# Gated pairwise-score mixing followed by a ternary-weight gated feed-forward block

A Trainium2 kernel in raw Bass, and a series of changes to it. Each change is traced through the code, then its result is given.

The kernel handles 16 tiles of 128 rows on hand-synchronised engine queues. Before the main loop it computes the two terms of the pairwise scores by matmul, quantises and transposes `w1` and `w2`, rounds `w3` for a transpose inside pass 0, and carries the first tiles part of the way. In pass t of the main loop the tensor engine computes, where those tiles exist, gate products for tile t + 3, up products for tile t and the last product of tile t - 1. The scalar engine applies activations and evacuates transposes from PSUM, the vector engine forms hidden values, scales and outputs, gpsimd normalises and rounds, and sync loads and stores. Counting semaphores order every reuse of the rings `x_ring`, `xn_ring`, `xqT`, `h_ring` and `out_ring` and of the PSUM banks.

## The reference

~~~python
import numpy as np
import jax
import jax.numpy as jnp
def _softmax(x, axis=-1):
    return jax.nn.softmax(x, axis=axis)
def _gelu(x):
    return jax.nn.gelu(x, approximate=True)
def _silu(x):
    return jax.nn.silu(x)
def _sigmoid(x):
    return jax.nn.sigmoid(x)
def _layernorm(x, axis=-1, eps=1e-05):
    m = jnp.mean(x, axis=axis, keepdims=True)
    v = jnp.var(x, axis=axis, keepdims=True)
    return (x - m) / jnp.sqrt(v + eps)
def _scatter_add(tgt, idx, src, axis=0):
    return tgt.at[idx].add(src)
def _segment_sum(src, seg, n):
    return jax.ops.segment_sum(src, seg, n)
kernel_name = 'mk_flamingo_gated_d1_seqx_r4_f5d297'
def setup_inputs(seed: int=0):
    np.random.seed(seed)
    _w = jnp.asarray
    def _rec_inputs():
        import jax
        import jax.numpy as jnp
        _rk = jax.random.key(seed)
        x = 0.5 + 0.2887 * jax.random.normal(jax.random.fold_in(_rk, 1), (4, 512, 512), jnp.float32)
        _lenS = 512 - jax.random.randint(jax.random.fold_in(_rk, 7), (4,), 0, max(1, 512 // 4) + 1, jnp.int32)
        _lenS2 = 512 - jax.random.randint(jax.random.fold_in(_rk, 8), (4,), 0, max(1, 512 // 4) + 1, jnp.int32)
        _ctx_512P = jax.random.normal(jax.random.fold_in(_rk, 11), (4, 16, 128), jnp.float32)
        _ctx_512c = jax.random.dirichlet(jax.random.fold_in(_rk, 511), 0.3 * jnp.ones((16,), jnp.float32), (4, 512))
        _ctx_512t = jnp.einsum('bsk,bkd->bsd', _ctx_512c, _ctx_512P)
        _ctx_512t = _ctx_512t * jax.lax.rsqrt(jnp.mean(jnp.square(_ctx_512t)) + 1e-12) * 0.953939
        ctx_512 = 7.22013e-05 + 1.00017 * (_ctx_512t + 0.3 * jax.random.normal(jax.random.fold_in(_rk, 611), (4, 512, 128), jnp.float32))
        _g = jax.random.normal(jax.random.fold_in(_rk, 9001), (2, 1), jnp.float32)
        _g = jnp.sign(_g) * jnp.maximum(jnp.abs(_g), 1.0) + (_g == 0) * 1.0
        g_xattn = _g[0]
        g_ffn = _g[1]
        return (x, ctx_512, g_xattn, g_ffn)
    x, ctx_512, g_xattn, g_ffn = _rec_inputs()
    def _L0_xattn_setup():
        import jax, jax.numpy as jnp
        import numpy as np
        P_ASEM = 0.6
        key = jax.random.key(seed)
        k1, k2, k3 = jax.random.split(key, 3)
        B, N, D = (8, 512, 128)
        x = jax.random.normal(k1, (B, N, D), dtype=jnp.float32)
        adj = jax.random.uniform(k2, (B, N, N), dtype=jnp.float32)
        bound = 1.0 / np.sqrt(2 * D)
        W = jax.random.uniform(k3, (1, 2 * D), dtype=jnp.float32, minval=-bound, maxval=bound)
        b = jnp.zeros((1,), dtype=jnp.float32)
        return {'x': x, 'adj': adj, 'W': W, 'b': b}
    _L0_xattn_all = _L0_xattn_setup()
    _L0_xattn_in = {k: v for k, v in _L0_xattn_all.items() if k in ('W', 'b')}
    del _L0_xattn_all
    def _L0_ffn_setup():
        import jax, jax.numpy as jnp
        import numpy as np
        EPS = 1e-05
        def _rmsnorm(x, eps=1e-06):
            return x * jax.lax.rsqrt(jnp.mean(x * x, axis=-1, keepdims=True) + eps)
        def _act_quant(x):
            scale = 127.0 / jnp.clip(jnp.max(jnp.abs(x), axis=-1, keepdims=True), EPS)
            return jnp.clip(jnp.round(x * scale), -128, 127) / scale
        def _weight_quant(w):
            scale = 1.0 / jnp.clip(jnp.mean(jnp.abs(w)), EPS)
            return jnp.clip(jnp.round(w * scale), -1, 1) / scale
        def _ste(a, q):
            return a + jax.lax.stop_gradient(q - a)
        def _bitlinear(x, w):
            xn = _rmsnorm(x)
            xq = _ste(xn, _act_quant(xn))
            wq = _ste(w, _weight_quant(w))
            return jnp.einsum('bsd,hd->bsh', xq, wq)
        key = jax.random.key(seed)
        k_x, k1, k2, k3 = jax.random.split(key, 4)
        B, S, D, H = (4, 1024, 512, 1408)
        return {'x': jax.random.normal(k_x, (B, S, D), dtype=jnp.float32), 'w1': jax.random.normal(k1, (H, D), dtype=jnp.float32) * 0.02, 'w2': jax.random.normal(k2, (H, D), dtype=jnp.float32) * 0.02, 'w3': jax.random.normal(k3, (D, H), dtype=jnp.float32) * 0.02}
    _L0_ffn_all = _L0_ffn_setup()
    _L0_ffn_in = {k: v for k, v in _L0_ffn_all.items() if k in ('w1', 'w2', 'w3')}
    del _L0_ffn_all
    return {'x': x, 'ctx_512': ctx_512, 'g_xattn': g_xattn, 'g_ffn': g_ffn, 'L0_xattn_W': _L0_xattn_in['W'], 'L0_xattn_b': _L0_xattn_in['b'], 'L0_ffn_w1': _L0_ffn_in['w1'], 'L0_ffn_w2': _L0_ffn_in['w2'], 'L0_ffn_w3': _L0_ffn_in['w3']}
def reference(x, ctx_512, g_xattn, g_ffn, L0_xattn_W, L0_xattn_b, L0_ffn_w1, L0_ffn_w2, L0_ffn_w3):
    import jax
    import jax.numpy as jnp
    def _L0_xattn_ref(x, adj, W, b):
        import jax, jax.numpy as jnp
        import numpy as np
        P_ASEM = 0.6
        D = x.shape[-1]
        Wi = W[:, :D]
        Wj = W[:, D:]
        si = jnp.einsum('bnd,d->bn', x, Wi[0])
        sj = jnp.einsum('bnd,d->bn', x, Wj[0])
        xij = jax.nn.sigmoid(si[:, :, None] + sj[:, None, :] + b[0])
        return P_ASEM * xij + (1.0 - P_ASEM) * adj
    def _L0_ffn_ref(x, w1, w2, w3):
        import jax, jax.numpy as jnp
        import numpy as np
        EPS = 1e-05
        def _rmsnorm(x, eps=1e-06):
            return x * jax.lax.rsqrt(jnp.mean(x * x, axis=-1, keepdims=True) + eps)
        def _act_quant(x):
            scale = 127.0 / jnp.clip(jnp.max(jnp.abs(x), axis=-1, keepdims=True), EPS)
            return jnp.clip(jnp.round(x * scale), -128, 127) / scale
        def _weight_quant(w):
            scale = 1.0 / jnp.clip(jnp.mean(jnp.abs(w)), EPS)
            return jnp.clip(jnp.round(w * scale), -1, 1) / scale
        def _ste(a, q):
            return a + jax.lax.stop_gradient(q - a)
        def _bitlinear(x, w):
            xn = _rmsnorm(x)
            xq = _ste(xn, _act_quant(xn))
            wq = _ste(w, _weight_quant(w))
            return jnp.einsum('bsd,hd->bsh', xq, wq)
        gate = jax.nn.silu(_bitlinear(x, w1))
        up = _bitlinear(x, w2)
        return _bitlinear(gate * up, w3)
    x = x + jnp.tanh(g_xattn[0]) * _L0_xattn_ref(ctx_512, _layernorm(x, axis=-1), L0_xattn_W, L0_xattn_b)
    x = x + jnp.tanh(g_ffn[0]) * _L0_ffn_ref(_layernorm(x, axis=-1), L0_ffn_w1, L0_ffn_w2, L0_ffn_w3)
    return x
_drawn_inputs = setup_inputs
def setup_inputs(seed=0):
    import zlib
    import numpy as np
    out = dict(_drawn_inputs(seed))
    spreads = {}
    factors = {}
    for name, (base, spread) in spreads.items():
        noise = np.random.default_rng([zlib.crc32(name.encode()), seed]).standard_normal(out[name].shape)
        drawn = base * np.exp(spread * noise) if base else spread * noise
        out[name] = jnp.asarray(drawn.astype(out[name].dtype))
    for name, factor in factors.items():
        out[name] = (out[name] * factor).astype(out[name].dtype)
    return out
~~~

## The kernel

This version passes the check below.

~~~python
from contextlib import ExitStack
import concourse.bass as bass
from concourse import mybir
ALU = mybir.AluOpType
ACT = mybir.ActivationFunctionType
F32 = mybir.dt.float32
F16 = mybir.dt.float16
AX_X = mybir.AxisListType.X
P = 128
BANK = 512
LN_EPS = 1e-5
RMS_EPS = 1e-6
QUANT_EPS = 1e-5
QMAX = 127.0
OFFSET = 1536.0
ROUND = float(2 ** 23 + 0x406600)
PRE = 3
XQ = 6
AHEAD = 3
def flamingo_gated_ffn(nc, x, ctx_in, g_xattn, g_ffn, W, b, w1, w2, w3, out):
    B, N, D = x.shape
    DC = ctx_in.shape[2]
    H = w1.shape[0]
    T = B * N // P
    TB = N // P
    KD = D // P
    KH = H // P
    CHUNKS = [(c, min(c + BANK, H)) for c in range(0, H, BANK)]
    NC = len(CHUNKS)
    WCOUNT = float(H * D)
    x_t = x.rearrange("b (t p) d -> (b t) p d", p=P)
    out_t = out.rearrange("b (t p) d -> (b t) p d", p=P)
    ctx_t = ctx_in.rearrange("b (t p) d -> b p t d", p=P)
    w_t = [w1.rearrange("(t p) d -> p t d", p=P), w2.rearrange("(t p) d -> p t d", p=P),
           w3.rearrange("(t p) h -> p t h", p=P)]
    W_ROWS = [KH, KH, KD]
    PIECES = [[(0, 3), (3, 6), (6, 9), (9, 11)], [(0, 3), (3, 6), (6, 9), (9, 11)],
              [(0, 1), (1, 2), (2, 3), (3, 4)]]
    NP = 4
    GROUPS = [(j, min(j + 2, KH)) for j in range(0, KH, 2)]
    NG = len(GROUPS)
    HALVES = [(0, 8), (8, KH)]
    es = ExitStack()
    with es:
        def sb(name, shape, dt=F32):
            return es.enter_context(nc.sbuf_tensor(name, shape, dt))
        def sem(name):
            return es.enter_context(nc.semaphore(name))
        ident16 = sb("ident16", [P, P], F16)
        ident32 = sb("ident32", [P, P])
        ones = sb("ones", [P, P])
        minus_half = sb("minus_half", [P, 1])
        w_cols = sb("w_cols", [P, 2])
        wj_wide = sb("wj_wide", [P, P])
        b_col = sb("b_col", [P, 1])
        g_cols = sb("g_cols", [P, 2])
        t_cols = sb("t_cols", [P, 2])
        t03 = sb("t03", [P, 1])
        t04 = sb("t04", [P, 2])
        sj_wide = sb("sj_wide", [P, B, N])
        si_half = sb("si_half", [P, T])
        x_ring = sb("x_ring", [P, 4, D])
        th_ring = sb("th_ring", [P, 2, D])
        x1_all = sb("x1_all", [P, T, D])
        xn_ring = sb("xn_ring", [P, 4, D])
        xqT = sb("xqT", [P, XQ, KD, P], F16)
        raw_room = sb("raw_room", [P, KH * D])
        raw2 = sb("raw2", [P, KH * D])
        raw3 = sb("raw3", [P, KH * D])
        h_ring = raw_room[:, 0:3 * H].rearrange("p (s h) -> p s h", s=3)
        hqT = raw_room[:, 3 * H:4 * H].bitcast(F16).rearrange("p (s k t) -> p s k t", s=2, k=KH)
        raw = [raw_room[:, :].rearrange("p (t d) -> p t d", d=D), raw2[:, :].rearrange("p (t d) -> p t d", d=D),
               raw3[:, :].rearrange("p (t h) -> p t h", h=H)]
        raw_low = [raw_room[:, :].bitcast(F16).rearrange("p (t d u) -> p t d u", d=D, u=2)[:, :, :, 0],
                   raw2[:, :].bitcast(F16).rearrange("p (t d u) -> p t d u", d=D, u=2)[:, :, :, 0],
                   raw3[:, :].bitcast(F16).rearrange("p (t h u) -> p t h u", h=H, u=2)[:, :, :, 0]]
        wT = [sb("w1T", [P, KD, H], F16), sb("w2T", [P, KD, H], F16), sb("w3T", [P, KH, D], F16)]
        g_ring = sb("g_ring", [P, 4 * H])
        gate = g_ring[:, :].rearrange("p (s h) -> p s h", s=4)
        ctx_sb = raw3[:, 0:T * DC].rearrange("p (t d) -> p t d", d=DC)
        ctxT = raw3[:, T * DC:T * DC + B * N].rearrange("p (b n) -> p b n", b=B)
        junk = sb("junk", [P, 2, 3 * D], F16)
        junk_x = sb("junk_x", [P, 2, D], F16)
        out_ring = sb("out_ring", [P, 2, D])
        bn = sb("bn", [P, T, 6])
        ln1 = sb("ln1", [P, T, 2])
        ln1_ve = sb("ln1_ve", [P, T])
        ln1_r = sb("ln1_r", [P, T])
        ln1_nu = sb("ln1_nu", [P, T])
        slope = sb("slope", [P, T])
        icept = sb("icept", [P, T])
        x1_sum = sb("x1_sum", [P, T])
        x1_sq = sb("x1_sq", [P, T])
        x1_ve = sb("x1_ve", [P, T])
        rnorm = sb("rnorm", [P, T])
        neg_mean = sb("neg_mean", [P, T])
        x_max = sb("x_max", [P, T])
        x_step = sb("x_step", [P, T])
        x_scale = sb("x_scale", [P, T])
        deq = sb("deq", [P, T, 2])
        h_sq = sb("h_sq", [P, T])
        h_max = sb("h_max", [P, T])
        h_ms = sb("h_ms", [P, T])
        h_r = sb("h_r", [P, T])
        h_floor = sb("h_floor", [P, T])
        h_step = sb("h_step", [P, T])
        h_scale = sb("h_scale", [P, T])
        h_norm_step = sb("h_norm_step", [P, T])
        h_deq = sb("h_deq", [P, T])
        w_abs = sb("w_abs", [P, 3, NP])
        w_tot = sb("w_tot", [P, 3])
        w_step = sb("w_step", [P, 3])
        w_neg = sb("w_neg", [P, 3])
        w_scale = sb("w_scale", [P, 3])
        w3_deq = sb("w3_deq", [P, 1])
        ps = [es.enter_context(nc.psum_tensor(f"ps{i}", [P, BANK], F32)) for i in range(8)]
        ps_gate, ps_up, ps_tr, ps_x, ps_y = ps[0:2], ps[2:4], ps[4:6], ps[6], ps[7]
        ps_tr16 = [t[:, :].bitcast(F16) for t in ps_tr]
        ps_x16 = ps_x[:, :].bitcast(F16)
        w_cols_in = sem("w_cols_in")
        small_in = sem("small_in")
        ctx_ld = [sem(f"ctx_ld{i}") for i in range(B)]
        x_in = [sem(f"x_in{i}") for i in range(4)]
        w_in = [[sem(f"w_in{w}_{i}") for i in range(NP)] for w in range(3)]
        consts = sem("consts")
        gates_th = sem("gates_th")
        smalls_v = sem("smalls_v")
        smalls_p = sem("smalls_p")
        wj_ready = sem("wj_ready")
        t_ready = sem("t_ready")
        ctxT_ps = sem("ctxT_ps")
        ctxT_sb = sem("ctxT_sb")
        sj_ps = sem("sj_ps")
        sj_sb = sem("sj_sb")
        si_ps = sem("si_ps")
        si_sb = sem("si_sb")
        w_abs_done = sem("w_abs_done")
        w_sum_ps = sem("w_sum_ps")
        w_scaled = sem("w_scaled")
        w_clip = sem("w_clip")
        w_q = sem("w_q")
        wT_ps = sem("wT_ps")
        wT_sb = sem("wT_sb")
        stats1 = sem("stats1")
        affine_done = sem("affine_done")
        slopes = sem("slopes")
        tanh_done = sem("tanh_done")
        x1_done = sem("x1_done")
        x1_sq_done = sem("x1_sq_done")
        xn_done = sem("xn_done")
        x_scaled = sem("x_scaled")
        xq_done = sem("xq_done")
        xT_ps = sem("xT_ps")
        xT_sb = sem("xT_sb")
        deq_done = sem("deq_done")
        gate_ps = sem("gate_ps")
        silu_done = sem("silu_done")
        up_ps = sem("up_ps")
        h_done = sem("h_done")
        h_sq_done = sem("h_sq_done")
        h_maxed = sem("h_maxed")
        h_floored = sem("h_floored")
        h_scaled = sem("h_scaled")
        hq_done = sem("hq_done")
        h_deq_done = sem("h_deq_done")
        hT_ps = sem("hT_ps")
        hT_sb = sem("hT_sb")
        y_ps = sem("y_ps")
        out_done = sem("out_done")
        out_st = [sem(f"out_st{i}") for i in range(2)]
        block = es.enter_context(nc.Block())
        @block.sync
        def _(sp):
            def load_x(i):
                if i >= 4:
                    sp.wait_ge(x1_done, i - 3)
                sp.dma_start(x_ring[:, i % 4, :], x_t[i]).then_inc(x_in[i % 4], 16)
            def load_w(w):
                for k, (lo, hi) in enumerate(PIECES[w]):
                    sp.dma_start(raw[w][:, lo:hi, :], w_t[w][:, lo:hi, :]).then_inc(w_in[w][k], 16)
            def load_ctx(n):
                sp.dma_start(ctx_sb[:, n * TB:(n + 1) * TB, :], ctx_t[n]).then_inc(ctx_ld[n], 16)
            w_halves = W.rearrange("o (a d) -> a d o", a=2)
            sp.dma_start(w_cols[:, 0:1], w_halves[0]).then_inc(w_cols_in, 16)
            sp.dma_start(w_cols[:, 1:2], w_halves[1]).then_inc(w_cols_in, 16)
            load_ctx(0)
            sp.dma_start(g_cols[:, 0:1], g_xattn.rearrange("(o a) -> o a", o=1).broadcast_to([P, 1])).then_inc(small_in, 16)
            sp.dma_start(g_cols[:, 1:2], g_ffn.rearrange("(o a) -> o a", o=1).broadcast_to([P, 1])).then_inc(small_in, 16)
            sp.dma_start(b_col[:, :], b.rearrange("(o a) -> o a", o=1).broadcast_to([P, 1])).then_inc(small_in, 16)
            load_x(0)
            load_x(1)
            load_w(0)
            load_x(2)
            load_x(3)
            for n in range(1, B):
                load_ctx(n)
            load_w(1)
            load_x(4)
            load_x(5)
            sp.wait_ge(si_ps, 2)
            load_w(2)
            load_x(6)
            load_x(7)
            for t in range(T + 2):
                if t + 8 < T:
                    load_x(t + 8)
                if t >= 2:
                    sp.wait_ge(out_done, t - 1)
                    sp.dma_start(out_t[t - 2], out_ring[:, t % 2, :]).then_inc(out_st[t % 2], 16)
            for s in range(2):
                sp.wait_ge(out_st[s], 16 * (T // 2))
        @block.gpsimd
        def _(pool):
            g = nc.gpsimd
            chain = [0]
            def link(ins):
                chain[0] += 1
                ins.then_inc(smalls_p, 1)
                pool.wait_ge(smalls_p, chain[0])
            g.memset(ones[:, :], 1.0).then_inc(consts, 1)
            link(g.memset(ident32[:, :], 0.0))
            g.affine_select(out=ident32[:, :], in_=ident32[:, :], compare_op=ALU.not_equal, fill=1.0,
                            base=0, pattern=[[-1, P]], channel_multiplier=1).then_inc(consts, 1)
            link(g.memset(ident16[:, :], 0.0))
            g.affine_select(out=ident16[:, :], in_=ident16[:, :], compare_op=ALU.not_equal, fill=1.0,
                            base=0, pattern=[[-1, P]], channel_multiplier=1).then_inc(consts, 1)
            link(g.memset(minus_half[:, :], -0.5))
            def slope_x(i):
                c = slice(i, i + 1)
                pool.wait_ge(stats1, i + 1)
                link(g.tensor_scalar(ln1_ve[:, c], ln1[:, c, 1], LN_EPS, None, ALU.add))
                link(g.tensor_tensor(ln1_r[:, c], ln1_ve[:, c], minus_half[:, :], ALU.pow))
                if i == 0:
                    pool.wait_ge(t_ready, 1)
                link(g.tensor_scalar(ln1_nu[:, c], ln1_r[:, c], t04[:, 1:2], None, ALU.mult))
                g.tensor_scalar(slope[:, c], ln1_r[:, c], t04[:, 0:1], 1.0, ALU.mult, ALU.add).then_inc(slopes, 1)
                g.tensor_scalar(icept[:, c], ln1[:, c, 0], ln1_nu[:, c], t03[:, 0:1], ALU.mult,
                                ALU.add).then_inc(slopes, 1)
            def normalise_x1(i):
                c = slice(i, i + 1)
                pool.wait_ge(x1_done, i + 1)
                g.tensor_scalar(neg_mean[:, c], x1_sum[:, c], -1.0 / D, None, ALU.mult)
                pool.wait_ge(x1_sq_done, i + 1)
                link(g.tensor_scalar(x1_ve[:, c], x1_sq[:, c], (1.0 + RMS_EPS) / D ** 3, RMS_EPS * LN_EPS, ALU.mult, ALU.add))
                link(g.tensor_tensor(rnorm[:, c], x1_ve[:, c], minus_half[:, :], ALU.pow))
                if i >= 4:
                    pool.wait_ge(xT_ps, i - 3)
                g.tensor_scalar(xn_ring[:, i % 4, :], x1_all[:, i, :], neg_mean[:, c], rnorm[:, c],
                                ALU.add, ALU.mult).then_inc(xn_done, 1)
            def round_x(i):
                pool.wait_ge(x_scaled, i + 1)
                xs = xn_ring[:, i % 4, :]
                g.tensor_scalar(xs, xs, x_scale[:, i:i + 1], ROUND, ALU.mult, ALU.add).then_inc(xq_done, 1)
            def round_w(w):
                for n, (lo, hi) in enumerate(GROUPS if w < 2 else PIECES[w]):
                    pool.wait_ge(w_clip, w * NG + n + 1)
                    r = raw[w][:, lo:hi, :]
                    g.tensor_scalar(r, r, w_scale[:, w:w + 1], ROUND, ALU.mult, ALU.add).then_inc(w_q, 1)
            def floor_h(t):
                c = slice(t, t + 1)
                pool.wait_ge(h_sq_done, t + 1)
                link(g.tensor_scalar(h_ms[:, c], h_sq[:, c], 1.0 / H, RMS_EPS, ALU.mult, ALU.add))
                link(g.tensor_tensor(h_r[:, c], h_ms[:, c], minus_half[:, :], ALU.pow))
                g.tensor_scalar(h_floor[:, c], h_ms[:, c], h_r[:, c], QUANT_EPS / QMAX, ALU.mult,
                                ALU.mult).then_inc(h_floored, 1)
            def round_h(t):
                c = slice(t, t + 1)
                pool.wait_ge(h_scaled, t + 1)
                r = h_ring[:, t % 3, :]
                g.tensor_scalar(r, r, h_scale[:, c], ROUND, ALU.mult, ALU.add).then_inc(hq_done, 1)
                if t == 0:
                    pool.wait_ge(w_scaled, 3)
                g.tensor_scalar(h_deq[:, c], h_step[:, c], h_r[:, c], w3_deq[:, 0:1], ALU.mult,
                                ALU.mult).then_inc(h_deq_done, 1)
            for i in (0, 1):
                slope_x(i)
            for i in (0, 1):
                normalise_x1(i)
            for i in (0, 1):
                round_x(i)
            round_w(0)
            for i in (2, 3):
                slope_x(i)
            for i in (2, 3):
                normalise_x1(i)
            for i in (2, 3):
                round_x(i)
            slope_x(4)
            round_w(1)
            normalise_x1(4)
            slope_x(5)
            round_w(2)
            for t in range(T + 1):
                if t >= 1:
                    round_h(t - 1)
                if t + 4 < T:
                    round_x(t + 4)
                if t + 5 < T:
                    normalise_x1(t + 5)
                if t + 6 < T:
                    slope_x(t + 6)
                if t < T:
                    floor_h(t)
        @block.scalar
        def _(act):
            s = nc.scalar
            def evac_ctx(n):
                act.wait_ge(ctxT_ps, n + 1)
                s.activation(ctxT[:, n, :], ps_up[0][:, :], ACT.Copy).then_inc(ctxT_sb, 1)
                act.wait_ge(sj_ps, n + 1)
                s.activation(sj_wide[:, n, :], ps_up[1][:, :], ACT.Copy).then_inc(sj_sb, 1)
            def sum_w(w):
                for k, (lo, hi) in enumerate(PIECES[w]):
                    n = w * NP + k
                    if n >= 2:
                        act.wait_ge(w_abs_done, n - 1)
                    act.wait_ge(w_in[w][k], 16)
                    v = raw[w][:, lo:hi, :]
                    j = junk[:, n % 2, 0:(hi - lo) * v.shape[2]].rearrange("p (t d) -> p t d", t=hi - lo)
                    s.activation(j, v, ACT.Abs, accum_out=w_abs[:, w, k:k + 1]).then_inc(w_abs_done, 1)
            def evac_w(w):
                for n, (lo, hi) in enumerate(GROUPS):
                    k = w * NG + n
                    act.wait_ge(wT_ps, k + 1)
                    m = hi - lo
                    if w < 2:
                        dst = wT[w][:, :, lo * P:hi * P]
                        src = ps_tr16[k % 2][:, 0:m * KD * P].rearrange("p (k c) -> p k c", k=KD)
                    else:
                        dst = wT[2][:, lo:hi, :]
                        src = ps_tr16[k % 2][:, 0:m * D].rearrange("p (k c) -> p k c", k=m)
                    s.activation(dst, src, ACT.Copy, bias=-OFFSET).then_inc(wT_sb, 1)
            def score(i):
                if i >= 2:
                    act.wait_ge(x1_done, i - 1)
                if i % TB == 0:
                    act.wait_ge(sj_sb, i // TB + 1)
                if i == 0 or i == TB:
                    act.wait_ge(si_sb, i // TB + 1)
                s.activation(th_ring[:, i % 2, :], sj_wide[:, i // TB, :], ACT.Tanh, bias=si_half[:, i:i + 1],
                             scale=0.5).then_inc(tanh_done, 1)
            def affine_x(i):
                act.wait_ge(slopes, 2 * i + 2)
                xs = x_ring[:, i % 4, :]
                s.activation(xs, xs, ACT.Identity, bias=icept[:, i:i + 1], scale=slope[:, i:i + 1]).then_inc(affine_done, 1)
            def deviations(i):
                act.wait_ge(x1_done, i + 1)
                if i >= 2:
                    act.wait_ge(x1_sq_done, i - 1)
                s.activation(junk_x[:, i % 2, :], x1_all[:, i, :], ACT.Square, bias=x1_sum[:, i:i + 1],
                             scale=-float(D), accum_out=x1_sq[:, i:i + 1]).then_inc(x1_sq_done, 1)
            def evac_x(i):
                if i >= XQ:
                    act.wait_ge(up_ps, NC * (i - XQ + 1))
                act.wait_ge(xT_ps, i + 1)
                s.activation(xqT[:, i % XQ, :, :], ps_x16[:, 0:D].rearrange("p (k c) -> p k c", k=KD), ACT.Copy,
                             bias=-OFFSET).then_inc(xT_sb, 1)
            def silu(i, c):
                n = NC * i + c
                lo, hi = CHUNKS[c]
                if c == 0:
                    act.wait_ge(deq_done, min(i + 1, PRE) if i < PRE else i + 2)
                if i >= 4:
                    act.wait_ge(h_done, n - 4 * NC + 1)
                act.wait_ge(gate_ps, n + 1)
                s.activation(gate[:, i % 4, lo:hi], ps_gate[n % 2][:, 0:hi - lo], ACT.Silu,
                             scale=deq[:, i, 0:1]).then_inc(silu_done, 1)
            def square(t):
                act.wait_ge(h_done, NC * (t + 1))
                if t >= 2:
                    act.wait_ge(h_sq_done, t - 1)
                else:
                    act.wait_ge(w_abs_done, 3 * NP)
                s.activation(junk[:, t % 2, 0:H], h_ring[:, t % 3, :], ACT.Square,
                             accum_out=h_sq[:, t:t + 1]).then_inc(h_sq_done, 1)
            def evac_h(t):
                for m, (lo, hi) in enumerate(HALVES):
                    act.wait_ge(hT_ps, 2 * t + m + 1)
                    if m == 0 and t >= 2:
                        act.wait_ge(y_ps, t - 1)
                    s.activation(hqT[:, t % 2, lo:hi, :],
                                 ps_tr16[m][:, 0:(hi - lo) * P].rearrange("p (k c) -> p k c", k=hi - lo), ACT.Copy,
                                 bias=-OFFSET).then_inc(hT_sb, 1)
            act.wait_ge(consts, 1)
            s.activation(junk_x[:, 1, 0:1], ones[:, 0:1], ACT.Silu).then_inc(gates_th, 1)
            act.wait_ge(small_in, 48)
            act.wait_ge(gates_th, 1)
            s.activation(t_cols[:, :], g_cols[:, :], ACT.Tanh).then_inc(gates_th, 1)
            evac_ctx(0)
            score(0)
            score(1)
            affine_x(0)
            affine_x(1)
            deviations(0)
            deviations(1)
            sum_w(0)
            evac_x(0)
            evac_x(1)
            score(2)
            score(3)
            evac_w(0)
            affine_x(2)
            affine_x(3)
            for c in range(NC):
                silu(0, c)
            deviations(2)
            deviations(3)
            for c in range(NC):
                silu(1, c)
            sum_w(1)
            evac_ctx(1)
            evac_ctx(2)
            evac_ctx(3)
            evac_x(2)
            evac_x(3)
            for c in range(NC):
                silu(2, c)
            score(4)
            affine_x(4)
            evac_w(1)
            deviations(4)
            sum_w(2)
            score(5)
            for t in range(T):
                if t + 5 < T:
                    affine_x(t + 5)
                if t + AHEAD < T:
                    silu(t + AHEAD, 0)
                if t + 5 < T:
                    deviations(t + 5)
                if t + AHEAD < T:
                    silu(t + AHEAD, 1)
                if t >= 1:
                    evac_h(t - 1)
                if t + AHEAD < T:
                    silu(t + AHEAD, 2)
                square(t)
                if t + 4 < T:
                    evac_x(t + 4)
                if t + 6 < T:
                    score(t + 6)
                if t == 0:
                    evac_w(2)
            evac_h(T - 1)
        @block.vector
        def _(dve):
            v = nc.vector
            chain = [0]
            def link(ins):
                chain[0] += 1
                ins.then_inc(smalls_v, 1)
                dve.wait_ge(smalls_v, chain[0])
            def stats_x(i):
                dve.wait_ge(x_in[i % 4], 16 * (i // 4 + 1))
                link(v.bn_stats(bn[:, i, :], x_ring[:, i % 4, :]))
                v.bn_aggr(ln1[:, i, :], bn[:, i, :]).then_inc(stats1, 1)
            def make_x1(i):
                dve.wait_ge(affine_done, i + 1)
                dve.wait_ge(tanh_done, i + 1)
                v.scalar_tensor_tensor(out=x1_all[:, i, :], in0=th_ring[:, i % 2, :], scalar=t03[:, 0:1],
                                       in1=x_ring[:, i % 4, :], op0=ALU.mult, op1=ALU.add,
                                       accum_out=x1_sum[:, i:i + 1]).then_inc(x1_done, 1)
            def scale_x(i):
                c = slice(i, i + 1)
                dve.wait_ge(xn_done, i + 1)
                link(v.tensor_reduce(out=x_max[:, c], in_=xn_ring[:, i % 4, :], axis=AX_X, op=ALU.max,
                                     apply_absolute_value=True))
                link(v.tensor_scalar(x_step[:, c], x_max[:, c], 1.0 / QMAX, QUANT_EPS / QMAX, ALU.mult, ALU.max))
                v.reciprocal(x_scale[:, c], x_step[:, c]).then_inc(x_scaled, 1)
            def scale_w(w):
                dve.wait_ge(w_sum_ps, w + 1)
                link(v.reduce_sum(w_tot[:, w:w + 1], ps_y[:, w * NP:(w + 1) * NP], AX_X))
                link(v.tensor_scalar(w_step[:, w:w + 1], w_tot[:, w:w + 1], 1.0 / WCOUNT, QUANT_EPS, ALU.mult, ALU.max))
                if w == 2:
                    v.tensor_scalar(w3_deq[:, 0:1], w_step[:, 2:3], t_cols[:, 1:2], None, ALU.mult)
                v.reciprocal(w_scale[:, w:w + 1], w_step[:, w:w + 1])
                v.tensor_scalar(w_neg[:, w:w + 1], w_step[:, w:w + 1], -1.0, None, ALU.mult).then_inc(w_scaled, 1)
                dve.wait_ge(w_scaled, w + 1)
            def clip_w(w):
                for lo, hi in (GROUPS if w < 2 else PIECES[w]):
                    r = raw[w][:, lo:hi, :]
                    v.tensor_scalar(r, r, w_step[:, w:w + 1], w_neg[:, w:w + 1], ALU.min, ALU.max).then_inc(w_clip, 1)
            def dequant(i, lo, hi):
                v.tensor_scalar(deq[:, i, lo:hi], w_step[:, lo:hi], x_step[:, i:i + 1], None, ALU.mult).then_inc(deq_done, 1)
            def hidden(t, c):
                n = NC * t + c
                lo, hi = CHUNKS[c]
                if c == 0 and t >= 3:
                    dve.wait_ge(hT_ps, 2 * (t - 2))
                if c == 0:
                    dve.wait_ge(deq_done, max(t + 2, PRE + 1))
                dve.wait_ge(silu_done, n + 1)
                dve.wait_ge(up_ps, n + 1)
                v.scalar_tensor_tensor(out=h_ring[:, t % 3, lo:hi], in0=ps_up[n % 2][:, 0:hi - lo],
                                       scalar=deq[:, t, 1:2], in1=gate[:, t % 4, lo:hi], op0=ALU.mult,
                                       op1=ALU.mult).then_inc(h_done, 1)
            def max_h(t):
                c = slice(t, t + 1)
                dve.wait_ge(h_done, NC * (t + 1))
                v.tensor_reduce(out=h_max[:, c], in_=h_ring[:, t % 3, :], axis=AX_X, op=ALU.max,
                                apply_absolute_value=True).then_inc(h_maxed, 1)
            def scale_h(t):
                c = slice(t, t + 1)
                dve.wait_ge(h_maxed, t + 1)
                dve.wait_ge(h_floored, t + 1)
                link(v.tensor_scalar(h_step[:, c], h_max[:, c], 1.0 / QMAX, h_floor[:, c], ALU.mult, ALU.max))
                v.reciprocal(h_scale[:, c], h_step[:, c]).then_inc(h_scaled, 1)
            def finish(t):
                if t >= 2:
                    dve.wait_ge(out_st[t % 2], 16 * (t // 2))
                dve.wait_ge(h_deq_done, t + 1)
                dve.wait_ge(y_ps, t + 1)
                v.scalar_tensor_tensor(out=out_ring[:, t % 2, :], in0=ps_y[:, :], scalar=h_deq[:, t:t + 1],
                                       in1=x1_all[:, t, :], op0=ALU.mult, op1=ALU.add).then_inc(out_done, 1)
            dve.wait_ge(consts, 1)
            dve.wait_ge(w_cols_in, 32)
            v.tensor_scalar(wj_wide[:, :], ones[:, :], w_cols[:, 1:2], None, ALU.mult).then_inc(wj_ready, 1)
            dve.wait_ge(gates_th, 2)
            v.tensor_scalar(t03[:, :], t_cols[:, 0:1], 0.3, None, ALU.mult)
            v.tensor_scalar(t04[:, 0:1], t_cols[:, 0:1], 0.4, None, ALU.mult)
            v.tensor_scalar(t04[:, 1:2], t_cols[:, 0:1], -0.4, None, ALU.mult).then_inc(t_ready, 1)
            dve.wait_ge(t_ready, 1)
            stats_x(0)
            stats_x(1)
            dve.wait_ge(si_ps, 1)
            v.tensor_scalar(si_half[:, 0:TB], ps_y[:, 64:64 + TB], b_col[:, 0:1], 0.5, ALU.add, ALU.mult).then_inc(si_sb, 1)
            make_x1(0)
            make_x1(1)
            scale_x(0)
            scale_x(1)
            scale_w(0)
            clip_w(0)
            stats_x(2)
            stats_x(3)
            dve.wait_ge(x_scaled, 2)
            dequant(0, 0, 1)
            dequant(1, 0, 1)
            make_x1(2)
            make_x1(3)
            dve.wait_ge(si_ps, 2)
            v.tensor_scalar(si_half[:, TB:T], ps_y[:, 64 + TB:64 + T], b_col[:, 0:1], 0.5, ALU.add,
                            ALU.mult).then_inc(si_sb, 1)
            scale_x(2)
            scale_x(3)
            dve.wait_ge(x_scaled, 4)
            dequant(2, 0, 1)
            stats_x(4)
            scale_w(1)
            clip_w(1)
            v.tensor_scalar(deq[:, 0:PRE, 1], x_step[:, 0:PRE], w_step[:, 1:2], None, ALU.mult).then_inc(deq_done, 1)
            dequant(3, 0, 2)
            make_x1(4)
            stats_x(5)
            scale_x(4)
            dve.wait_ge(x_scaled, 5)
            dequant(4, 0, 2)
            scale_w(2)
            clip_w(2)
            for t in range(T):
                if t + 5 < T:
                    make_x1(t + 5)
                hidden(t, 0)
                if t + 6 < T:
                    stats_x(t + 6)
                hidden(t, 1)
                if t + 5 < T:
                    scale_x(t + 5)
                hidden(t, 2)
                if t + 5 < T:
                    dequant(t + 5, 0, 2)
                max_h(t)
                if t >= 1:
                    finish(t - 1)
                scale_h(t)
            finish(T - 1)
        @block.tensor
        def _(pe):
            m = nc.tensor
            def cross_scores(n):
                pe.wait_ge(ctx_ld[n], 16)
                if n >= 1:
                    pe.wait_ge(ctxT_sb, n)
                for k in range(TB):
                    last = m.transpose(ps_up[0][:, k * P:(k + 1) * P], ctx_sb[:, n * TB + k, :], ident32[:, :])
                last.then_inc(ctxT_ps, 1)
                pe.wait_ge(ctxT_sb, n + 1)
                if n >= 1:
                    pe.wait_ge(sj_sb, n)
                m.matmul(ps_up[1][:, :], wj_wide[:, :], ctxT[:, n, :], start=True, stop=True).then_inc(sj_ps, 1)
                for i in range(n * TB, (n + 1) * TB):
                    last = m.matmul(ps_y[:, 64 + i:65 + i], ctxT[:, n, (i % TB) * P:(i % TB + 1) * P],
                                    w_cols[:, 0:1], start=True, stop=True)
                return last
            def sum_w(w):
                pe.wait_ge(w_abs_done, NP * (w + 1))
                pe.wait_ge(si_sb, min(w + 1, 2))
                if w >= 1:
                    pe.wait_ge(w_scaled, w)
                m.matmul(ps_y[:, w * NP:(w + 1) * NP], ones[:, :], w_abs[:, w, :], start=True,
                         stop=True).then_inc(w_sum_ps, 1)
            def transpose_w(w):
                for n, (lo, hi) in enumerate(GROUPS):
                    k = w * NG + n
                    if k >= 2:
                        pe.wait_ge(wT_sb, k - 1)
                    pe.wait_ge(w_q, k + 1 if w < 2 else 2 * NG + NP)
                    at = 0
                    if w < 2:
                        blocks = [(t, d) for d in range(KD) for t in range(lo, hi)]
                    else:
                        blocks = [(t, j) for j in range(lo, hi) for t in range(KD)]
                    for t, d in blocks:
                        last = m.transpose(ps_tr16[k % 2][:, at:at + P], raw_low[w][:, t, d * P:(d + 1) * P], ident16[:, :])
                        at += P
                    last.then_inc(wT_ps, 1)
            xn_low = xn_ring[:, :, :].bitcast(F16).rearrange("p s (d u) -> p s d u", u=2)[:, :, :, 0]
            h_low = raw_room[:, 0:3 * H].bitcast(F16).rearrange("p (s h u) -> p s h u", s=3, u=2)[:, :, :, 0]
            def transpose_x(i):
                if i >= 1:
                    pe.wait_ge(xT_sb, i)
                pe.wait_ge(xq_done, i + 1)
                for k in range(KD):
                    last = m.transpose(ps_x16[:, k * P:(k + 1) * P], xn_low[:, i % 4, k * P:(k + 1) * P], ident16[:, :])
                last.then_inc(xT_ps, 1)
            def product(i, c, w, bank, free, done):
                n = NC * i + c
                lo, hi = CHUNKS[c]
                if n >= 2:
                    pe.wait_ge(free, n - 1)
                for k in range(KD):
                    last = m.matmul(bank[n % 2][:, 0:hi - lo], xqT[:, i % XQ, k, :], wT[w][:, k, lo:hi],
                                    start=(k == 0), stop=(k == KD - 1))
                last.then_inc(done, 1)
            def gate_product(i, c):
                if c == 0:
                    pe.wait_ge(xT_sb, i + 1)
                product(i, c, 0, ps_gate, silu_done, gate_ps)
            def up_product(i, c):
                product(i, c, 1, ps_up, h_done, up_ps)
            def transpose_h(t):
                pe.wait_ge(hq_done, t + 1)
                for n, (lo, hi) in enumerate(HALVES):
                    if t >= 1:
                        pe.wait_ge(hT_sb, 2 * t - 1 + n)
                    for k in range(lo, hi):
                        last = m.transpose(ps_tr16[n][:, (k - lo) * P:(k - lo + 1) * P],
                                           h_low[:, t % 3, k * P:(k + 1) * P], ident16[:, :])
                    last.then_inc(hT_ps, 1)
            def last_product(t):
                if t >= 1:
                    pe.wait_ge(out_done, t)
                for k in range(KH):
                    if k in (0, 8):
                        pe.wait_ge(hT_sb, 2 * t + 1 + k // 8)
                    last = m.matmul(ps_y[:, :], hqT[:, t % 2, k, :], wT[2][:, k, :], start=(k == 0), stop=(k == KH - 1))
                last.then_inc(y_ps, 1)
            pe.wait_ge(consts, 3)
            pe.wait_ge(wj_ready, 1)
            cross_scores(0).then_inc(si_ps, 1)
            transpose_x(0)
            transpose_x(1)
            sum_w(0)
            transpose_w(0)
            pe.wait_ge(wT_sb, NG)
            for i in (0, 1):
                for c in range(NC):
                    gate_product(i, c)
            pe.wait_ge(w_scaled, 1)
            for n in range(1, B):
                last = cross_scores(n)
            last.then_inc(si_ps, 1)
            transpose_x(2)
            transpose_x(3)
            for c in range(NC):
                gate_product(2, c)
            sum_w(1)
            transpose_w(1)
            sum_w(2)
            pe.wait_ge(wT_sb, 2 * NG)
            for t in range(T):
                for c in range(NC):
                    if c == 2 and t >= 1:
                        transpose_h(t - 1)
                    if t + AHEAD < T:
                        gate_product(t + AHEAD, c)
                    up_product(t, c)
                if t + 4 < T:
                    transpose_x(t + 4)
                if t == 0:
                    pe.wait_ge(w_scaled, 3)
                    transpose_w(2)
                    pe.wait_ge(wT_sb, 3 * NG)
                else:
                    last_product(t - 1)
            transpose_h(T - 1)
            last_product(T - 1)
_INS = ['x', 'ctx_512', 'g_xattn', 'g_ffn', 'L0_xattn_W', 'L0_xattn_b', 'L0_ffn_w1', 'L0_ffn_w2', 'L0_ffn_w3']
_OUTS = [((4, 512, 512), 'float32')]
def kernel(**inputs):
    import numpy as _np
    import concourse.bacc as _bacc
    from concourse import mybir as _mybir
    from concourse.bass_utils import run_bass_kernel_spmd as _run
    nc = _bacc.Bacc("TRN2", target_bir_lowering=False, num_devices=1)
    arrays, args = {}, []
    for name in _INS:
        a = _np.ascontiguousarray(inputs[name])
        arrays[f"in_{name}_dram"] = a
        args.append(nc.dram_tensor(f"in_{name}_dram", a.shape, _mybir.dt.from_np(a.dtype), kind="ExternalInput").ap())
    for i, (shape, dtype) in enumerate(_OUTS):
        dt = _mybir.dt.from_np(_np.dtype(dtype))
        args.append(nc.dram_tensor(f"out_{i}_dram", shape, dt, kind="ExternalOutput").ap())
    flamingo_gated_ffn(nc, *args)
    r = _run(nc, [arrays], core_ids=[0])
    return r.results[0]["out_0_dram"]
~~~

## The check

Each version is built for the chip and then run in the instruction-level simulator with its race detector on. The run must end, and the outputs must be finite and agree with the reference within bounds. A version can fail by a data race (a PSUM bank conflict among them), a semaphore race, a deadlock, NaN or inf, wrong values, a read of memory that it has not written, or a refusal by the build. The simulator fills memory that was never written with NaN and refuses most reads of bytes that still belong to an earlier tile.

## Change 1, to the kernel above

~~~diff
--- before.py
+++ after.py
@@ -557,6 +557,8 @@
             scale_w(2)
             clip_w(2)
             for t in range(T):
+                if t >= 2:
+                    finish(t - 2)
                 if t + 5 < T:
                     make_x1(t + 5)
                 hidden(t, 0)
~~~

The change adds a call of `finish(t - 2)` at the head of the vector engine's main loop and leaves the existing calls of `finish` in place. Two things are to be checked: whether each `out_done` count awaited by `last_product` and the output stores stands for the tile they assume, and whether `ps_y` holds the product of tile `t` whenever `finish(t)` reads it.

Each `finish` call adds one to `out_done`. Vector pass 1 runs `finish(0)` (count 1); pass 2 runs `finish(0)` again (2), then `finish(1)` (3). The store of tile 1 asks for count 2, which the repeated `finish(0)` supplies while `out_ring[:, 1, :]` is unwritten.

`ps_y` survives. `last_product(1)` follows `up_product(2, 2)`, whose `h_done` wait of 7 means `hidden(2, 0)`, queued behind the repeated `finish(0)`; the Trainium skill, "PSUM — Partial Sum Buffer", gives VectorE a strict FIFO.

The break is in the output slot. Count 1 releases the store of tile 0, a DMA that reads `out_ring[:, 0, :]` and raises `out_st[0]` to 16 when done. The repeated `finish(0)` writes that slot. Its waits, `h_deq_done` 1 and `y_ps` 1, were met at the first call, and `if t >= 2:` skips the `out_st` wait, so write and read are unordered. The rewritten values are identical, so this overlap breaks only the simulator's rule. The tile 1 miscount would harm a chip, but it needs the increment that this same write makes on completion.

Verdict: it fails with a data race.

Result: the version failed with a data race.

~~~text
RaceCondition: Single-core race (core 0)
WRITE(out_ring) without proper synchronization with prior op READ(out_ring) that updates out_st0 to 16, but this WRITE only waited on out_st0 >= 0. The prior op is SDMA packets on HWDGE queue of SP (qSPDynamicHW) engines 0,1,2,3,4,5,6,7,8,9,10,11,12,13,14,15 (#32 on engine 0).
Prior Instruction I-93 :  SP DMACopy wait:S[out_done]>=1 out=[dt.float32@out_0_dram_set:[[512, 128], [1, 512]]] in=[dt.float32@out_ring_set:[[1024, 128], [1, 512]]] queue=qSPDynamicHW mode=Copy oob_is_err=True cce_op=AluOpType.bypass single_packet=False ant_dge_precooked=True  update:S[out_st0]+=16
[cut]
~~~

## Change 2, to the kernel above

~~~diff
--- before.py
+++ after.py
@@ -39,6 +39,8 @@
     NP = 4
     GROUPS = [(j, min(j + 2, KH)) for j in range(0, KH, 2)]
     NG = len(GROUPS)
+    DVE_GROUPS = [3, 5]
+    POOL_GROUPS = [n for n in range(NG) if n not in DVE_GROUPS]
     HALVES = [(0, 8), (8, KH)]
     es = ExitStack()
     with es:
@@ -77,8 +79,10 @@
         wT = [sb("w1T", [P, KD, H], F16), sb("w2T", [P, KD, H], F16), sb("w3T", [P, KH, D], F16)]
         g_ring = sb("g_ring", [P, 4 * H])
         gate = g_ring[:, :].rearrange("p (s h) -> p s h", s=4)
-        ctx_sb = raw3[:, 0:T * DC].rearrange("p (t d) -> p t d", d=DC)
-        ctxT = raw3[:, T * DC:T * DC + B * N].rearrange("p (b n) -> p b n", b=B)
+        x1_rows = x1_all[:, :, :].rearrange("p t d -> p (t d)")
+        CTX_AT = T * D - T * DC - B * N
+        ctx_sb = x1_rows[:, CTX_AT:CTX_AT + T * DC].rearrange("p (t d) -> p t d", d=DC)
+        ctxT = x1_rows[:, CTX_AT + T * DC:T * D].rearrange("p (b n) -> p b n", b=B)
         junk = sb("junk", [P, 2, 3 * D], F16)
         junk_x = sb("junk_x", [P, 2, D], F16)
         out_ring = sb("out_ring", [P, 2, D])
~~~

The change moves `ctx_sb` and `ctxT` from `raw3` to the end of `x1_all` and defines two group lists. Two things are to be checked: whether the tiles `make_x1` writes before `cross_scores` has finished lie outside the columns from `CTX_AT` on, and whether the `si_ps` wait orders the last reads of `ctx_sb` and `ctxT` before `make_x1` writes those columns.

`x1_all` holds `T * D` = 8192 columns per partition, and `T * DC` and `B * N` are 2048 each, so `CTX_AT` is 4096. `ctx_sb` covers columns 4096 to 6143 and `ctxT` 6144 to 8191, which are tiles 8 to 15 of `x1_all`. `make_x1(i)` writes columns 512i to 512i + 511. Ahead of `dve.wait_ge(si_ps, 2)` the only `make_x1` calls on the vector queue are `make_x1(0)` to `make_x1(3)`, ending at column 2047.

`si_ps` gets its first count from the last matmul of `cross_scores(0)` and its second from the last of `cross_scores(3)`. Matmuls complete in program order (the Trainium skill, "TensorE: Matmul & The Clock Gate"), so count 2 closes every transpose out of `ctx_sb` and every matmul out of `ctxT`. Their writers come earlier still: the loads under `ctx_ld[n]` 16, `evac_ctx(n)` under `ctxT_sb` n + 1.

`make_x1(8)`, in pass t = 3, stands behind the wait on the vector queue. `deviations` and `normalise_x1` read those tiles only after `x1_done` i + 1, so they find x1 there.

Verdict: it passes the check.

Result: the version passed the check.

## Change 3, to the kernel above

~~~diff
--- before.py
+++ after.py
@@ -679,13 +679,14 @@
             pe.wait_ge(wT_sb, 2 * NG)
             for t in range(T):
                 for c in range(NC):
-                    if c == 2 and t >= 1:
-                        transpose_h(t - 1)
+                    if c == 2:
+                        if t + 4 < T:
+                            transpose_x(t + 4)
+                        if t >= 1:
+                            transpose_h(t - 1)
                     if t + AHEAD < T:
                         gate_product(t + AHEAD, c)
                     up_product(t, c)
-                if t + 4 < T:
-                    transpose_x(t + 4)
                 if t == 0:
                     pe.wait_ge(w_scaled, 3)
                     transpose_w(2)
~~~

The change issues `transpose_x(t + 4)` before the third chunk's products and ahead of `transpose_h(t - 1)`, leaving the other engines' order unchanged. Two things are to be checked: whether the `xq_done` and `xT_sb` counts it awaits can be reached without later tensor-engine work, and whether `evac_h(t - 1)`, which the scalar engine runs before `evac_x(t + 4)`, can still get its `hT_ps` counts.

`transpose_x(t + 4)` asks `xT_sb` t + 4 and `xq_done` t + 5. The first comes from `evac_x(t + 3)`, which the scalar queue runs in pass t - 1 after `square(t - 1)`; that asks `h_done` 3t, reached through `up_product(t - 1, 2)`. The second comes from `round_x(t + 4)`, behind `round_h(t - 1)` on gpsimd. Those two ask for `scale_x(t + 4)` and `scale_h(t - 1)`, both in vector pass t - 1, where `finish(t - 2)` needs `last_product(t - 2)` from tensor pass t - 1. At t = 0, `evac_x(3)` runs before the loop, and `round_x(4)` follows `round_w(2)`, whose `clip_w(2)` rests on the pre-loop `sum_w(2)`.

In pass t the scalar queue waits in `evac_h(t - 1)` for `hT_ps` 2t - 1 and 2t. The tensor queue reaches `transpose_h(t - 1)` once `transpose_x(t + 4)` is issued, and that call rests on scalar pass t - 1. `transpose_h(t - 1)` itself asks `hq_done` t, from the same `round_h(t - 1)`, and `hT_sb` up to 2t - 2, from `evac_h(t - 2)`. The counts arrive, and `evac_x(t + 4)` later finds `xT_ps` at t + 5.

Verdict: it passes the check.

Result: the version passed the check.
